# A change to a kernel

A Trainium2 kernel in raw Bass for eight cores. Each change is traced through the code before it is run; then its result is given, and at the end why.

## The inputs

From the reference program:

~~~python
kernel_name = 'mk_seq_postln_d1_jaxref_1024_fc5a3f'
def setup_inputs(seed: int = 0):
    np.random.seed(seed)
    _w = jnp.asarray
    def _L0_attn_setup():
        import jax, jax.numpy as jnp
        import numpy as np
        NUM_HEADS = 16
        key = jax.random.key(seed)
        ks = jax.random.split(key, 9)
        B, L, D = (8, 1024, 1024)
        H, dk, dv = (NUM_HEADS, 64, 64)
        s = 0.02
        return {'x': jax.random.normal(ks[0], (B, L, D), dtype=jnp.float32), 'Wq': jax.random.normal(ks[1], (D, H * dk), dtype=jnp.float32) * s, 'bq': jax.random.normal(ks[2], (H * dk,), dtype=jnp.float32) * s, 'Wk': jax.random.normal(ks[3], (D, H * dk), dtype=jnp.float32) * s, 'bk': jax.random.normal(ks[4], (H * dk,), dtype=jnp.float32) * s, 'Wv': jax.random.normal(ks[5], (D, H * dv), dtype=jnp.float32) * s, 'bv': jax.random.normal(ks[6], (H * dv,), dtype=jnp.float32) * s, 'Wo': jax.random.normal(ks[7], (H * dv, D), dtype=jnp.float32) * s, 'bo': jax.random.normal(ks[8], (D,), dtype=jnp.float32) * s}
    _L0_attn_in = _L0_attn_setup()
    def _L0_ffn_setup():
        import jax, jax.numpy as jnp
        import numpy as np
        EPS = 1e-05
        def _quantize(W):
            gamma = jnp.mean(jnp.abs(W))
            return jnp.clip(jnp.round(W / (gamma + EPS)), -1.0, 1.0)
        key = jax.random.key(seed)
        k_x, k_w1, k_b1, k_w2, k_b2 = jax.random.split(key, 5)
        n_embd = 1024
        d_ff = 4 * n_embd
        B, S = (4, 4096)
        bound1 = 1.0 / np.sqrt(n_embd)
        bound2 = 1.0 / np.sqrt(d_ff)
        x = jax.random.normal(k_x, (B, S, n_embd), dtype=jnp.float32)
        W1 = jax.random.uniform(k_w1, (d_ff, n_embd), jnp.float32, -bound1, bound1)
        b1 = jax.random.uniform(k_b1, (d_ff,), jnp.float32, -bound1, bound1)
        W2 = jax.random.uniform(k_w2, (n_embd, d_ff), jnp.float32, -bound2, bound2)
        b2 = jax.random.uniform(k_b2, (n_embd,), jnp.float32, -bound2, bound2)
        return {'x': x, 'W1': W1, 'b1': b1, 'W2': W2, 'b2': b2}
    _L0_ffn_in = _L0_ffn_setup()
    _d = {
        "L0_attn_x": _L0_attn_in["x"],
        "L0_attn_Wq": _L0_attn_in["Wq"],
        "L0_attn_bq": _L0_attn_in["bq"],
        "L0_attn_Wk": _L0_attn_in["Wk"],
        "L0_attn_bk": _L0_attn_in["bk"],
        "L0_attn_Wv": _L0_attn_in["Wv"],
        "L0_attn_bv": _L0_attn_in["bv"],
        "L0_attn_Wo": _L0_attn_in["Wo"],
        "L0_attn_bo": _L0_attn_in["bo"],
        "L0_ffn_W1": _L0_ffn_in["W1"],
        "L0_ffn_b1": _L0_ffn_in["b1"],
        "L0_ffn_W2": _L0_ffn_in["W2"],
        "L0_ffn_b2": _L0_ffn_in["b2"],
    }
    _x0 = _d["L0_attn_x"]
    _d["L0_attn_x"] = jax.random.normal(jax.random.fold_in(jax.random.key(seed), 1), (2, 8192, 1024), dtype=_x0.dtype)
    del _x0
    return _d
~~~

## The kernel

This version passes the check below. Parts that the changes do not touch are left out, as marked.

~~~python
import numpy as np
import concourse.bass as bass
import concourse.mybir as mybir
from concourse.bass_utils import run_bass_kernel_spmd
from contextlib import ExitStack
F32 = mybir.dt.float32
BF16 = mybir.dt.bfloat16
AF = mybir.ActivationFunctionType
ALU = mybir.AluOpType
AX = mybir.AxisListType
AP = bass.AP
NB = 4
NP = 8
STEPS = 64
HSTEPS = NP * STEPS
TOTAL = NB * HSTEPS
DRAIN = 3
PTR = 10
QR = 3
WR = 6
CR = 4
OR = 4
O_AT = 28
SOFT_SCALE = float(2.0 ** -10)
LN_EPS = 1e-5
QN = 4096 * 1024
RECS = 8
X_LAG = 30
NORM_LAG = 3
EARLY = 3
LN_GAP = 13
RATE = 3.22
EXP_SLOTS = 4.2
PAUSE = 8
def slots_of(group):
    return {"f2": 64, "s": 1}.get(group[0], 16)
def ffn_groups(h, first=0):
    return ([("o", h, t) for t in range(first, 4)] + [("f1", h, i) for i in range(16)]
            + [("f2", h, i) for i in range(4)])
PRO = ([("k", 0, m) for m in range(4)] + [("q", 0, 0)] + [("v", 0, f) for f in range(4)])
WSUM = {("v", 1, 3): ("s", 0, 0), ("q", 2, 1): ("s", 0, 1)}
ATT = ([("q", 0, m) for m in range(1, 4)] + [("k", h, m) for h in range(1, 4) for m in range(4)]
       + [("v", h, f) for h in range(1, 4) for f in range(4)]
       + [("q", h, m) for h in range(1, 4) for m in range(4)]
       + [g for h in range(3) for g in ffn_groups(h)] + [("o", NB - 1, t) for t in range(EARLY)])
ATT = [x for g in ATT for x in ([g, WSUM[g]] if g in WSUM else [g])]
E1 = 8
TAIL = ([("e1", NB - 1, i) for i in range(E1 // 2)] + [("o", NB - 1, 3)]
        + [("e1", NB - 1, i) for i in range(E1 // 2, E1)] + [("f1", NB - 1, i) for i in range(E1, 16)]
        + [("g1", NB - 1, i) for i in range(E1)] + [("f2", NB - 1, i) for i in range(4)])
HIDDEN = {"e1": (0, 384), "f1": (0, 512), "g1": (384, 512)}
GROUPS = PRO + ATT + TAIL
GIDX = {g: i for i, g in enumerate(GROUPS)}
NPRO, NATT = len(PRO), len(PRO) + len(ATT)
UNITS = [(p, g, (b + i) % 2, odd) for p in range(NB * NP) for b in range(16) for i in range(2)
         for g in (2 * b, 2 * b + 1) for odd in range(2)]
def value_count(p, g):
    return 64 * p + 4 * (g // 2) + 3 + g % 2
def is_switch(group, k):
    return k % 8 == 4 if group[0] == "f2" else k == 8
def plan():
    due, after = [0.0] * len(UNITS), TOTAL + 2.0
    for u in reversed(range(len(UNITS))):
        p, g, _, _ = UNITS[u]
        due[u] = min(STEPS * p + 2 * g + PTR - 2 + 0.67, after)
        after = due[u] - (2.3 if u % 128 == 0 else 0.34)
    rows, at, sums = [], {}, {}
    clock, last_exp, exp_before = 0.0, 0.0, 0.0
    u, value_free = 0, 0.0
    G, k, filler_free, filler_step = NPRO, 0, 0.0, 1
    credit = 0.0
    for s in range(TOTAL + DRAIN):
        row, kind = [], ""
        if s < TOTAL:
            clock = max(clock, exp_before + 0.5) + 1
            exp_before, last_exp = last_exp, max(last_exp, clock + 1.2) + EXP_SLOTS
            credit = min(credit + RATE, 4.5)
        else:
            credit = 99.0
        while credit >= 1:
            value = (u < len(UNITS) and s >= STEPS * UNITS[u][0] + 2 * UNITS[u][1] + 3 and clock >= value_free
                     and not (kind == "value" and u % 8 == 4))
            fill = s < TOTAL and G < NATT and s >= filler_step and clock >= filler_free
            if fill:
                switch = is_switch(GROUPS[G], k)
                if kind == "fill" and switch:
                    fill = False
                if k == slots_of(GROUPS[G]) - 1 and (clock < value_free or u % 128 > 120):
                    fill = False
            if value and (not fill or due[u] <= s + len(row) / 3):
                row.append(UNITS[u])
                kind = "value"
                u += 1
                if u % 128 == 0:
                    value_free = clock + 1 + PAUSE
                    sums[u // 128 - 1] = s
            elif fill:
                row.append(G)
                kind = "fill"
                at.setdefault(G, []).append(s)
                k += 1
                if k == slots_of(GROUPS[G]):
                    G, k, filler_free = G + 1, 0, clock + 1 + PAUSE
                    name, h, i = GROUPS[G]
                    if name == "o":
                        filler_step = HSTEPS * h + STEPS * (2 * i + 2) + O_AT
                        if h > 0:
                            filler_step = max(filler_step, at[GIDX["f2", h - 1, i // 2 * 2 + 1]][-1] + X_LAG)
# ... lines 109 to 117 left out
SLOTS, FILL_AT, SUMS_AT = plan()
ENDS = {FILL_AT[G][-1]: G for G in range(NPRO, NATT)}
SUMS_TAKEN = {s: p for p, s in SUMS_AT.items()}
NORM_OF = {next((t for t in range(s + NORM_LAG, s + NORM_LAG + 3) if t in SUMS_TAKEN), s + NORM_LAG): G
           for s, G in ENDS.items()}
def bank(G):
    if G < NPRO:
        return G % 3, G - 3
    if G < NATT:
        return 0, (G - 1 if G > NPRO else 6)
    i = G - NATT
    return i % 3, (G - 3 if i >= 3 else G - 1 if i == 0 else -1)
BY_ACT = {G for G in range(NATT, len(GROUPS)) if GROUPS[G][0] in HIDDEN}
TAKEN = {G: 2 * sum(1 for k in range(G) if (k in BY_ACT) == (G in BY_ACT)) for G in range(len(GROUPS))}
def side_plan():
    ends, taken = set(ENDS), set(SUMS_AT.values())
    norm, prep = {}, {}
    def is_free(s, long):
        near = (s - 1, s, s + 1, s + 2) if long else (s - 1, s, s + 1)
        return not (s in norm or any(n in ends or n in taken for n in near))
# ... lines 138 to 141 left out
                s += 1
            norm[s] = (p, k)
            s += 1
    s = 6
    for i in range(128):
        while not is_free(s, i >= 64) or i >= 64 and s + 1 in norm:
            s += 1
# ... lines 149 to 151 left out
NORM, PREP = side_plan()
NORMED = {p: s for s, (p, k) in NORM.items() if k == RECS + 1}
assert all(NORMED[NP * h + 2 * t + 1] < FILL_AT[GIDX["o", h, t]][0] for _, h, t in ATT if _ == "o")
QUANT_AT = {i - 64: s for s, i in PREP.items() if i >= 64}
SUMMED = {i // 32: s for s, i in PREP.items() if i in (31, 63)}
assert all(SUMMED[w] + 4 < FILL_AT[GIDX["s", 0, w]][0] < QUANT_AT[32 * w] for w in range(2))
CHUNKS = [c for G, (kind, h, i) in enumerate(GROUPS)
          for c in ([(G, i, True)] if kind in HIDDEN else
                    [(G, 16 + (i % 2) * 8 + k, k == 7) for k in range(8)] if kind == "f2" else [])]
CHUNK = {}
for number, (G, _, _) in enumerate(CHUNKS):
    CHUNK.setdefault(G, number)
CHUNK_INC = [sum(1 for _, _, last in CHUNKS[:c + 1] if not last) for c in range(len(CHUNKS))]
def chunk_use(c, last):
    at, i = FILL_AT[CHUNKS[c][0]], CHUNKS[c][1]
    return at[15 * last] if i < 16 else at[i % 8 * 8 + 7 * last]
assert all(QUANT_AT[2 * c + 1] + 10 < chunk_use(c, 0) for c in range(32))
STAGED = [g for g in PRO + ATT if g[0] == "q" or (g[0] in "kv" and g[1] >= 1)]
SIDX = {g: i for i, g in enumerate(STAGED)}
def staged_count(n, ring):
    return sum(32 if STAGED[k][0] == "q" else 16 for k in range(n + 1) if k % ring == n % ring)
SR = 3
KV_AT = 26
def build_nc():
    nc = bass.Bass("TRN2", target_bir_lowering=False)
    def dram(name, shape, dtype=F32, kind="ExternalInput"):
        return nc.dram_tensor(name, shape, dtype, kind=kind)
    xh = dram("x", [2048, 1024])
    xth = dram("xT", [NB, 128, 4096])
    wh = {k: dram(n, [128, 8192]) for k, n in (("q", "Wq"), ("k", "Wk"), ("v", "Wv"))}
# ... lines 182 to 192 left out
    def alloc(name, shape, dtype):
        at = off[0]
        nbytes = shape[-1] * (2 if dtype == BF16 else 4)
        off[0] = at + ((nbytes + 31) // 32) * 32
        assert off[0] <= 229344, f"sbuf overflow at {name}: {off[0]}"
        return nc.alloc_sbuf_tensor_at(name, shape, dtype, offset=at)
    K = alloc("K", [128, 4096], BF16)
    V = alloc("V", [128, 8192], BF16)
    Q = alloc("Q", [128, QR * 1024], BF16)
    PT = alloc("PT", [128, PTR * 1024], BF16)
# ... lines 203 to 226 left out
    W = {"k": alloc("Wk_sb", [128, 8192], BF16), "v": alloc("Wv_sb", [128, 8192], BF16)}
    C0 = off[0]
    W["q"] = alloc("Wq_sb", [128, 8192], BF16)
    xT = [alloc(f"xT{i}", [128, 4096], BF16) for i in range(3)]
    bk_bc = alloc("bk_bc", [128, 1024], F32)
    bq_bc = alloc("bq_bc", [128, 1024], F32)
    off[0] = A0
    Wo = alloc("Wo_sb", [128, 8192], BF16)
# ... lines 235 to 240 left out
    with ExitStack() as es:
        E = es.enter_context
        psS = E(nc.psum_tensor("psS", [128, 2048], F32))
        psO = E(nc.psum_tensor("psO", [128, 1024], F32))
        psF = E(nc.psum_tensor("psF", [128, 1024], F32))
        def sem(name):
            return E(nc.semaphore(name))
        sW = {k: sem(f"sW{k}") for k in "kqvo"}
        sXT = [sem(f"sXT{i}") for i in range(3)]
        sBias, sBias2 = sem("sBias"), sem("sBias2")
        sStg = [sem(f"sStg{i}") for i in range(SR)]
        sQ = [sem(f"sQ{i}") for i in range(QR)]
# ... lines 253 to 260 left out
        pS, pV, pF, pW, pX = sem("pS"), sem("pV"), sem("pF"), sem("pW"), sem("pX")
        pT = sem("pT")
        aExp, aEv = sem("aExp"), sem("aEv")
        vInit, vEv, vO, vRec, vMul = sem("vInit"), sem("vEv"), sem("vO"), sem("vRec"), sem("vMul")
# ... lines 265 to 267 left out
        blk = E(nc.Block())
        def out_banks(G):
            i = bank(G)[0]
            if i == 0:
                return psF[:, 0:512], psF[:, 512:1024]
            at = (i - 1) * 1024
            return psS[:, at:at + 512], psS[:, at + 512:at + 1024]
        @blk.gpsimd
        def _(e):
            def load_xt(h):
                e.dma_start(xT[h % 3][:, :], AP(xth, h * 524288, [[4096, 128], [1, 4096]])
                            ).then_inc(sXT[h % 3], 16)
            def load_w(k):
                e.dma_start(W[k][:, :], wh[k].ap()[:, :]).then_inc(sW[k], 16)
            e.memset(mhalf[:, :], -0.5).then_inc(gInit, 1)
            load_xt(0)
            load_w("k")
            load_w("q")
            load_w("v")
            load_xt(1)
            load_xt(2)
            def load_x1(h, t):
                if h > 0:
                    e.wait_ge(sY[t], 16 * h)
                e.dma_start(x1[:, t * 1024:t * 1024 + 1024],
                            AP(xh, (h * 512 + t * 128) * 1024, [[1024, 128], [1, 1024]])).then_inc(sX1[t], 16)
            def add_bo(h, t):
                e.wait_ge(sX1[t], 16 * (h + 1))
                e.tensor_tensor(x1[:, t * 1024:t * 1024 + 1024], x1[:, t * 1024:t * 1024 + 1024],
                                bo_bc[:, :], ALU.add).then_inc(gBo, 1)
            def add_b2(h, t):
                e.wait_ge(vLn1, 4 * h + t + 1)
                e.tensor_tensor(x1[:, t * 1024:t * 1024 + 1024], x1[:, t * 1024:t * 1024 + 1024],
                                b2_bc[:, :], ALU.add).then_inc(gB2, 1)
            def inverse_std(t, n):
                inverse[0] += 1
                e.wait_ge(vMv, inverse[0])
                if inverse[0] > 1:
                    e.wait_ge(gRstd, inverse[0] - 1)
                e.tensor_scalar(vareps[:, 0:n], AP(mv, 2 * t + 1, [[8, 128], [2, n]]), LN_EPS, None, ALU.add
                                ).then_inc(gVar, 1)
                e.wait_ge(gVar, inverse[0])
                e.tensor_tensor(rstd[:, t:t + n], vareps[:, 0:n], mhalf[:, 0:n], ALU.pow).then_inc(gRstd, 1)
# ... lines 311 to 313 left out
            for s in range(TOTAL):
# ... lines 315 to 318 left out
                if s in ENDS:
                    kind, h, i = GROUPS[ENDS[s]]
                    if (kind, h, i) == ("q", 0, 3):
                        e.wait_ge(pF, ENDS[s] + 1)
                        load_xt(3)
                    if kind == "v" and 4 * (h - 1) + i < 8:
                        m = 4 * (h - 1) + i
                        if m == 0:
                            e.wait_ge(pF, GIDX["k", 3, 3] + 1)
                        e.dma_start(Wo[:, m * 1024:m * 1024 + 1024],
                                    AP(woh, m * 131072, [[1024, 128], [1, 1024]])).then_inc(sW["o"], 16)
                    if kind == "q" and h == 1:
                        load_x1(0, i)
# ... lines 332 to 350 left out
        def _(e):
            e.dma_start(bk_bc[:, :], AP(bkh, 0, [[0, 128], [1, 1024]])).then_inc(sBias, 16)
            e.dma_start(bq_bc[:, :], AP(bqh, 0, [[0, 128], [1, 1024]])).then_inc(sBias, 16)
            e.dma_start(bvc[:, :], bvh.ap()[:, :]).then_inc(sBias, 16)
            e.dma_start(b1c[:, :], b1h.ap()[:, :]).then_inc(sBias, 16)
            def store_stage(G):
                kind, h, m = GROUPS[G]
                e.wait_ge(vEv, 2 * G + 2)
                n = SIDX[kind, h, m]
                at = (n % SR) * 1024
                if kind == "v":
                    e.dma_start(AP(vsh, (8 * h + 2 * m) * 65536, [[512, 128], [65536, 2], [1, 512]]),
                                stg[:, at:at + 1024]).then_inc(sStg[n % SR], 16)
                    return
                if kind == "k":
                    e.dma_start(AP(ksh, (4 * h + m) * 131072, [[1024, 128], [1, 1024]]),
                                stg[:, at:at + 1024]).then_inc(sStg[n % SR], 16)
                    return
                for par in range(2):
                    e.dma_start(AP(qsh, (8 * h + 2 * m + par) * 65536, [[1024, 64], [1, 1024]]),
                                stg[64 * par:64 * par + 64, at:at + 1024]).then_inc(sStg[n % SR], 16)
            def load_q(p):
                h, j = p // NP, p % NP
                n = SIDX["q", h, j // 2]
                e.wait_ge(sStg[n % SR], staged_count(n, SR))
                if p >= QR:
                    e.wait_ge(pS, STEPS * (p - QR + 1))
                for par in range(2):
                    e.dma_start(Q[64 * par:64 * par + 64, (p % QR) * 1024:(p % QR) * 1024 + 1024],
                                AP(qsh, (8 * h + j) * 65536, [[1024, 64], [1, 1024]])).then_inc(sQ[p % QR], 16)
# ... lines 381 to 394 left out
            def load_chunk(c):
# ... lines 396 to 401 left out
                else:
                    e.wait_ge(pF, GIDX["q", 3, 3] + 1)
                i = CHUNKS[c][1]
                if i < 16:
# ... lines 406 to 410 left out
            def prep_load(i):
                if i >= CR:
                    e.wait_ge(vPrep, i - CR + 1)
                src = w1h if i % 64 < 32 else w2h
                e.dma_start(Wch[:, (i % CR) * 1024:(i % CR) * 1024 + 1024],
                            AP(src, (i % 32) * 131072, [[1024, 128], [1, 1024]])
                            ).then_inc(sWch[i % CR], 16)
            def prep_store(i):
                e.wait_ge(vPrep, i + 1)
                dst = wq1h if i % 64 < 32 else wq2h
                e.dma_start(AP(dst, (i % 32) * 131072, [[1024, 128], [1, 1024]]),
                            qout[:, (i % OR) * 1024:(i % OR) * 1024 + 1024]).then_inc(sQw[i % OR], 16)
            def transpose_x1(h, t):
                e.wait_ge(vX1bf, 4 * h + t + 1)
                e.dma_start_transpose(AP(x1T, t * 128, [[4096, 128], [512, 8], [1, 128]]),
                                      x1bf[t % 2][:, :]).then_inc(sX1T[t % 2], 16)
            def store_y(h, t):
                e.wait_ge(vY, 4 * h + t + 1)
                e.dma_start(AP(yh, (h * 512 + t * 128) * 1024, [[1024, 128], [1, 1024]]),
                            x1[:, t * 1024:t * 1024 + 1024]).then_inc(sY[t], 16)
            store_stage(GIDX["q", 0, 0])
            load_q(0)
            load_q(1)
            e.wait_ge(pS, 1)
            e.dma_start(bo_bc[:, :], AP(boh, 0, [[0, 128], [1, 1024]])).then_inc(sBias2, 16)
            e.dma_start(b2_bc[:, :], AP(b2h, 0, [[0, 128], [1, 1024]])).then_inc(sBias2, 16)
            for i in range(CR):
                prep_load(i)
            chunk = 0
            for s in range(TOTAL):
                if s in ENDS:
                    G = ENDS[s]
# ... lines 443 to 482 left out
            for t in (2, 3):
                for half in range(2):
                    e.wait_ge(vY, 4 * NB - 1 + (t - 2) * 2 + half)
                    e.dma_start(AP(yh, ((NB - 1) * 512 + t * 128) * 1024 + half * 512, [[1024, 128], [1, 512]]),
                                x1[:, t * 1024 + half * 512:t * 1024 + half * 512 + 512]).then_inc(sY[t], 16)
            for t in range(4):
                e.wait_ge(sY[t], 16 * NB + (16 if t >= 2 else 0))
        @blk.tensor
        def _(e):
            def group_wait(G, second):
                prev = bank(G)[1]
                if prev >= 0:
                    e.wait_ge(aEv if prev in BY_ACT else vEv, TAKEN[prev] + 1 + second)
            def proj_operands(G, tile, kc, lo, hi):
                kind, h, i = GROUPS[G]
                w, x = W[kind], xT[h % 3]
                if kind == "v":
                    at = kc * 1024 + (2 * i + tile) * 128
                    return w[lo:hi, at:at + 128], x[lo:hi, kc * 512:kc * 512 + 512]
                at = kc * 1024 + tile * 512
                return x[lo:hi, kc * 512 + i * 128:kc * 512 + i * 128 + 128], w[lo:hi, at:at + 512]
            def out_operands(G, tile, m, lo, hi):
                t, at = GROUPS[G][2], m * 1024 + tile * 512
                return A2[lo:hi, m * 512 + t * 128:m * 512 + t * 128 + 128], Wo[lo:hi, at:at + 512]
            def ffn1_operands(G, tile, kc, lo, hi):
                first, end = HIDDEN[GROUPS[G][0]]
                at = tile * 1024 + kc * 128
                return (ring[CHUNK[G] % WR][lo:hi, at:at + 128],
                        x1T[lo:hi, kc * 512 + first:kc * 512 + end])
            def ffn2_operands(G, tile, oc, lo, hi):
                _, h, i = GROUPS[G]
                c = CHUNK[G] + oc // 4
                at = oc * 512 + (i // 2 * 2 + tile) * 128
                return hT[lo:hi, at:at + 128], ring[c % WR][lo:hi, (oc % 4) * 512:(oc % 4) * 512 + 512]
            def sum_operands(G, tile, kc, lo, hi):
                w = GROUPS[G][2]
                return ones[lo:hi, :], gacc[lo:hi, w:w + 1]
            OPERANDS = {"s": sum_operands, "k": proj_operands, "q": proj_operands, "v": proj_operands, "o": out_operands,
                        "e1": ffn1_operands, "f1": ffn1_operands, "g1": ffn1_operands, "f2": ffn2_operands}
            def group_inputs(G):
                kind, h, i = GROUPS[G]
                if kind in "kqv" and (i == 0 or G == NPRO):
                    e.wait_ge(sXT[h % 3], 16 * (h // 3 + 1))
                    e.wait_ge(sW[kind], 16)
                if kind == "s":
                    e.wait_ge(vGacc, i + 1)
                if kind == "o":
                    if i == 0:
                        e.wait_ge(sW["o"], 16 * 8)
                    e.wait_ge(vMul, 2 * (NP * h + 2 * i + 2))
                if kind in HIDDEN:
                    if i == 0 or (kind, h, i) == ("f1", NB - 1, E1):
                        e.wait_ge(sX1T[0], 32 * (h + 1))
                        e.wait_ge(sX1T[1], 32 * (h + 1) - (16 if kind == "e1" else 0))
                    c = CHUNK[G]
                    e.wait_ge(sRing[c % WR], 16 * (c // WR + 1))
                if kind == "f2" and i == 0:
                    e.wait_ge(aEv if G - 1 in BY_ACT else vEv, TAKEN[G - 1] + 2)
            def chunk_input(G, oc):
                c = CHUNK[G] + oc // 4
                e.wait_ge(sRing[c % WR], 16 * (c // WR + 1))
            switches = [0]
            def filler_slots(G):
                kind = GROUPS[G][0]
                n = slots_of(GROUPS[G])
                X, Y = out_banks(G)
                def one(tile, kc, upper, out):
                    lo = 64 * upper
                    st, mv_ = OPERANDS[kind](G, tile, kc, lo, lo + 64)
                    first = k == 0
                    return e.matmul(out[:, 0:1] if kind == "s" else out, st, mv_, start=first, stop=(k == n - 1), tile_position=(lo, 0))
# ... lines 554 to 582 left out
            def whole_group(G):
                kind = GROUPS[G][0]
                n = slots_of(GROUPS[G]) // 2
                X, Y = out_banks(G)
                group_inputs(G)
                for kc in range(n):
# ... lines 589 to 596 left out
                    if kc == n - 1:
                        mm.then_inc(pF, 1)
                    elif kind == "f2" and kc % 4 == 3:
                        mm.then_inc(pW, 1)
            def last_group(G):
                order = [(0, 0), (0, 1)] + [x for k in range(6) for x in ((0, k + 2), (1, k))] + [(1, 6), (1, 7)]
                X, Y = out_banks(G)
                group_inputs(G)
                for tile, c in order:
# ... lines 606 to 612 left out
                    if c == 7:
                        mm.then_inc(pF if tile else pT, 1)
                    elif tile == 1:
                        mm.then_inc(pW, 1)
            def filler():
                for G in range(NPRO, NATT):
                    yield from filler_slots(G)
            def scores(s):
                p, r = s // STEPS, s % STEPS
                h, g, half = p // NP, r // 2, r % 2
                if r == 0:
                    e.wait_ge(sQ[p % QR], 32 * (p // QR + 1))
                if p % NP == 0 and h >= 1 and r % 16 == 0:
                    e.wait_ge(sK[r // 16], 16 * h)
                if s == 0:
                    e.wait_ge(vEv, 2 * NPRO)
                at, q = (s % 2) * 1024, (p % QR) * 1024 + half * 512
                mm = e.matmul(psS[:, at:at + 512], K[0:64, g * 128:g * 128 + 128], Q[0:64, q:q + 512],
                              start=True, stop=True, tile_position=(0, 0))
                if s >= 2:
                    mm._wait_ge(aExp, s - 1)
                e.matmul(psS[:, at + 512:at + 1024], K[64:128, g * 128:g * 128 + 128], Q[64:128, q:q + 512],
                         start=True, stop=True, tile_position=(64, 0)).then_inc(pS, 1)
            side_now, done_units = [0], [0]
            def values(s, p, g, side, odd):
                h, m, fb, first = p // NP, g // 8, g % 8, side == g // 2 % 2
                if g == 0 and first and odd == 0 and p >= 1:
                    e.wait_ge(vO, p)
                if p % NP == 0 and h >= 1 and fb == 0 and first and odd == 0:
                    e.wait_ge(sV[m], 32 * h)
                if s >= TOTAL:
                    e.wait_ge(aExp, STEPS * p + 2 * g + 2)
                v = ((2 * m + odd) * 8 + fb) * 128
                def one(half, upper):
                    lo, at = 64 * upper, ((STEPS * p + 2 * g + half) % PTR) * 1024 + odd * 512
                    return e.matmul(psO[:, half * 512:half * 512 + 512], V[lo:lo + 64, v:v + 128],
                                    PT[lo:lo + 64, at:at + 512], start=(g == 0 and first and odd == 0),
                                    stop=(g == 31 and not first and odd == 1), tile_position=(lo, 0))
                mm = one(0, side)
                if side != side_now[0]:
                    mm._wait_ge(pV, done_units[0])
                    side_now[0] = side
                last = one(1, 1 - side)
                if odd == 1:
                    last.then_inc(pV, 1)
                    done_units[0] += 1
# ... lines 659 to 675 left out
        def _(e):
            e.wait_ge(vInit, 1)
            e.activation(warm[0:1, 8:16], warm[0:1, 0:8], AF.Exp)
            for s in range(TOTAL):
                if s >= PTR and s % 2 == 0:
                    e.wait_ge(pV, value_count((s - PTR) // STEPS, (s - PTR) % STEPS // 2))
                e.activation(PT[:, (s % PTR) * 1024:(s % PTR) * 1024 + 1024],
                             psS[:, (s % 2) * 1024:(s % 2) * 1024 + 1024], AF.Exp, scale=SOFT_SCALE
                             )._wait_ge(pS, s + 1).then_inc(aExp, 1)
            for G in range(NATT, len(GROUPS)):
                if G in BY_ACT:
                    kind, _, i = GROUPS[G]
                    first, end = HIDDEN[kind]
                    e.wait_ge(pF, G + 1)
                    for tile, ps in enumerate(out_banks(G)):
                        oc = 2 * i + tile
# ... lines 692 to 694 left out
        def _(e):
            own = [0]
            def done(ins):
                own[0] += 1
                ins.then_inc(vOwn, 1)
                e.wait_ge(vOwn, own[0])
            e.memset(warm[0:1, 0:8], 0.0).then_inc(vInit, 1)
            e.memset(ones[:, :], 1.0)
            e.memset(AP(V, 64, [[8192, 128], [128, 64], [1, 64]]), 1.0)
            def threshold(G, w):
                X, Y = out_banks(G)
                e.wait_ge(pF, G + 1)
                e.tensor_copy(gsum[:, w:w + 1], X[:, 0:1]).then_inc(vEv, 1)
                e.wait_ge(vEv, TAKEN[G] + 1)
                e.tensor_tensor(gsum[:, w:w + 1], Y[:, 0:1], gsum[:, w:w + 1], ALU.add).then_inc(vEv, 1)
                e.wait_ge(vEv, TAKEN[G] + 2)
                c1, c2 = 0.5 / QN, 0.5 * LN_EPS
                e.tensor_scalar(thr[:, 2 * w:2 * w + 1], gsum[:, w:w + 1], c1, c2, ALU.mult, ALU.add)
                done(e.tensor_scalar(thr[:, 2 * w + 1:2 * w + 2], gsum[:, w:w + 1], -c1, -c2, ALU.mult, ALU.add))
            def evacuate(G):
                kind, h, i = GROUPS[G]
                if kind == "s":
                    threshold(G, i)
                    return
                X, Y = out_banks(G)
                e.wait_ge(pF, G + 1)
                for tile, ps in enumerate((X, Y)):
                    if kind in "kqv":
                        n, at = SIDX.get((kind, h, i)), i * 1024 + tile * 512
                        if n is None:
                            dst = (K[:, at:at + 512] if kind == "k" else
                                   AP(V, (2 * i + tile) * 128, [[8192, 128], [1024, 8], [1, 64]]))
                        else:
                            if n >= SR and tile == 0:
                                e.wait_ge(sStg[n % SR], staged_count(n - SR, SR))
                            dst = stg[:, (n % SR) * 1024 + tile * 512:(n % SR) * 1024 + tile * 512 + 512]
                        if kind == "v":
                            ins = e.tensor_scalar(dst, ps, bvc[:, 2 * i + tile:2 * i + tile + 1], None, ALU.add)
                        else:
                            bias = bk_bc if kind == "k" else bq_bc
                            ins = e.tensor_tensor(dst, ps, bias[:, tile * 512:tile * 512 + 512], ALU.add)
                    elif kind == "o":
                        if tile == 0:
                            e.wait_ge(gBo, 4 * h + i + 1)
                        at = i * 1024 + tile * 512
                        ins = e.tensor_tensor(x1[:, at:at + 512], ps, x1[:, at:at + 512], ALU.add)
                    elif kind == "f1":
                        oc = 2 * i + tile
                        ins = e.tensor_scalar(hT[:, oc * 512:oc * 512 + 512], ps, b1c[:, oc:oc + 1], 0.0,
                                              ALU.add, ALU.max)
                    else:
                        t = i // 2 * 2 + tile
                        if i % 2 == 0:
                            e.wait_ge(gB2, 4 * h + t + 1)
                        at = t * 1024 + (i % 2) * 512
                        ins = e.tensor_tensor(x1[:, at:at + 512], ps, x1[:, at:at + 512], ALU.add)
                    ins.then_inc(vEv, 1)
                if kind == "o":
                    half_moments(G, i, 0)
                    half_moments(G, i, 1)
                    moments((i,))
                if kind == "f2":
                    half_moments(G, i // 2 * 2, i % 2)
                    half_moments(G, i // 2 * 2 + 1, i % 2)
                    if i % 2 == 1:
                        moments((i - 1, i))
            def half_moments(G, t, half):
                e.wait_ge(vEv, TAKEN[G] + 1 + (half if GROUPS[G][0] == "o" else t % 2))
                if half == 0 and moved[0] > 0:
                    e.wait_ge(vMv, moved[0])
                at = t * 1024 + half * 512
                e.bn_stats(stats[:, t * 12 + half * 6:t * 12 + half * 6 + 6], x1[:, at:at + 512]).then_inc(vSt, 1)
                halves[0] += 1
            def moments(tiles):
                e.wait_ge(vSt, halves[0])
                for t in tiles:
                    ins = e.bn_aggr(mv[:, 2 * t:2 * t + 2], stats[:, t * 12:t * 12 + 12])
                ins.then_inc(vMv, 1)
                moved[0] += 1
                e.wait_ge(vMv, moved[0])
            moved, halves, normed = [0], [0], [0]
            def norm1(h, t):
                normed[0] += 1
                e.wait_ge(gRstd, normed[0])
                k = 2 * h + t // 2
                if k >= 1:
                    e.wait_ge(sX1T[t % 2], 16 * k)
                x = x1[:, t * 1024:t * 1024 + 1024]
                e.tensor_scalar(x1bf[t % 2][:, :], x, mv[:, 2 * t:2 * t + 1], rstd[:, t:t + 1],
                                ALU.subtract, ALU.mult).then_inc(vX1bf, 1)
                e.wait_ge(vX1bf, 4 * h + t + 1)
                e.tensor_scalar(x, x, mv[:, 2 * t:2 * t + 1], rstd[:, t:t + 1],
                                ALU.subtract, ALU.mult).then_inc(vLn1, 1)
            def norm2(h, t):
                if t % 2 == 0:
                    normed[0] += 1
                e.wait_ge(gRstd, normed[0])
                x = x1[:, t * 1024:t * 1024 + 1024]
                e.tensor_scalar(x, x, mv[:, 2 * t:2 * t + 1], rstd[:, t:t + 1],
                                ALU.subtract, ALU.mult).then_inc(vY, 1)
            def normalize(G):
                kind, h, i = GROUPS[G]
                if kind == "o":
                    norm1(h, i)
                elif kind == "f2" and i % 2 == 1:
                    norm2(h, i - 1)
                    norm2(h, i)
# ... lines 802 to 820 left out
            def take_sums(p):
                e.wait_ge(pV, STEPS * (p + 1))
                if p >= 1:
                    e.wait_ge(vMul, 2 * p)
                e.tensor_copy(o_sb[:, 0:512], psO[:, 0:512])
                e.tensor_copy(o_sb[:, 512:1024], psO[:, 512:1024]).then_inc(vO, 1)
            def invert(p, k):
                last = p == NB * NP - 1
                if k == 0:
                    e.wait_ge(pV if last else vO, 64 * (p + 1) if last else p + 1)
                if last and k == 0:
                    e.wait_ge(vMul, 2 * p)
                c = k * (1024 // RECS)
                sums = psO if last else o_sb
                e.reciprocal(rec[:, c:c + 1024 // RECS], sums[64:128, c:c + 1024 // RECS]).then_inc(vRec, 1)
            def divide(p, par):
                if par == 0:
                    e.wait_ge(vRec, RECS * (p + 1))
                e.tensor_tensor(AP(A2, par * 64 * 4096 + (p % NP) * 64, [[4096, 64], [512, 8], [1, 64]]),
                                AP(psO if p == NB * NP - 1 else o_sb, par, [[1024, 64], [2, 8], [16, 64]]),
                                AP(rec, par, [[1024, 64], [2, 8], [16, 64]]), ALU.mult).then_inc(vMul, 1)
            def normalize_queries(p, k):
                if k < RECS:
                    invert(p, k)
                else:
                    divide(p, k - RECS)
# ... lines 847 to 870 left out
            G = len(GROUPS) - 1
            for t, ps, ready, count in ((2, out_banks(G)[0], pT, 1), (3, out_banks(G)[1], pF, G + 1)):
                at = t * 1024 + 512
                e.wait_ge(ready, count)
                e.tensor_tensor(x1[:, at:at + 512], ps, x1[:, at:at + 512], ALU.add).then_inc(vEv, 1)
                half_moments(G, t, 1)
                moments((t,))
# ... lines 878 to 884 left out
ENDS_OF = {GROUPS[G]: s for s, G in ENDS.items()}
def kernel(L0_attn_x, L0_attn_Wq, L0_attn_bq, L0_attn_Wk, L0_attn_bk,
           L0_attn_Wv, L0_attn_bv, L0_attn_Wo, L0_attn_bo,
           L0_ffn_W1, L0_ffn_b1, L0_ffn_W2, L0_ffn_b2):
    def f32(a):
        return np.ascontiguousarray(np.asarray(a, dtype=np.float32))
    def rows(w):
        return f32(f32(w).reshape(8, 128, 1024).transpose(1, 0, 2).reshape(128, 8192))
    x = f32(L0_attn_x).reshape(16384, 1024)
    com = dict(
        Wq=rows(L0_attn_Wq), Wk=rows(L0_attn_Wk), Wv=rows(L0_attn_Wv), Wo=f32(f32(L0_attn_Wo).reshape(8, 128, 1024)),
        bq=f32(L0_attn_bq), bk=f32(L0_attn_bk), bo=f32(L0_attn_bo), b2=f32(L0_ffn_b2),
        bv=f32(f32(L0_attn_bv).reshape(8, 128).T), b1=f32(f32(L0_ffn_b1).reshape(32, 128).T),
        W1=f32(f32(L0_ffn_W1).reshape(32, 128, 8, 128).transpose(0, 3, 2, 1).reshape(32, 128, 1024)),
# ... lines 899 to 910 left out
~~~

## The check

Each version is built for the chip and then run in the instruction-level simulator with its race detector on. The run must end, and the outputs must be finite and agree with the reference within bounds. A version can fail by a data race, a semaphore race, a deadlock, NaN or inf, wrong values, a read of memory that it has not written, or a refusal by the build. The simulator fills memory that was never written with NaN and refuses most reads of bytes that still belong to an earlier tile. The race detector takes semaphore waits and drains, with what follows from them, as order. Queue order serves between TensorE's matmuls and transposes, except in the row-tile case below; on another engine it does not order a compute instruction's write after an earlier compute instruction's read, whatever the distance. It also counts as data races, when nothing orders them, two engines on one PSUM bank and 32-partition quadrant, reads included; two matmuls from different row tiles of one tiling mode into one bank and quadrant; and two Pool instructions in which different Q7 cores both read or both write the same 16 partitions, the cores being counted from each operand's start partition. A wait on an engine's compute instruction covers its earlier compute instructions. Most reads of SBUF or PSUM bytes last written under another tensor's name are refused, padding included.

## Change 1, to the kernel above

~~~diff
--- before.py
+++ after.py
@@ -1,3 +1,4 @@
+import math
 import numpy as np
 import concourse.bass as bass
 import concourse.mybir as mybir
@@ -29,17 +30,21 @@
 NORM_LAG = 3
 EARLY = 3
 LN_GAP = 13
-RATE = 3.22
+URGENT_RATE = 4.0
+RATE = 3.26
 EXP_SLOTS = 4.2
+PREP_AT = 30
 PAUSE = 8
 def slots_of(group):
     return {"f2": 64, "s": 1}.get(group[0], 16)
 def ffn_groups(h, first=0):
     return ([("o", h, t) for t in range(first, 4)] + [("f1", h, i) for i in range(16)]
             + [("f2", h, i) for i in range(4)])
-PRO = ([("k", 0, m) for m in range(4)] + [("q", 0, 0)] + [("v", 0, f) for f in range(4)])
+PRO = [("q", 0, 0), ("v", 0, 0), ("kh", 0, 0), ("kh", 0, 1)]
+URGENT = [("v", 0, 1), ("kh", 0, 2), ("kh", 0, 3), ("v", 0, 2), ("v", 0, 3)]
+LANDED = {("v", 0, 1): 2, ("kh", 0, 2): 11, ("v", 0, 2): 15, ("v", 0, 3): 20}
 WSUM = {("v", 1, 3): ("s", 0, 0), ("q", 2, 1): ("s", 0, 1)}
-ATT = ([("q", 0, m) for m in range(1, 4)] + [("k", h, m) for h in range(1, 4) for m in range(4)]
+ATT = (URGENT + [("q", 0, m) for m in range(1, 4)] + [("k", h, m) for h in range(1, 4) for m in range(4)]
        + [("v", h, f) for h in range(1, 4) for f in range(4)]
        + [("q", h, m) for h in range(1, 4) for m in range(4)]
        + [g for h in range(3) for g in ffn_groups(h)] + [("o", NB - 1, t) for t in range(EARLY)])
@@ -54,6 +59,8 @@
 NPRO, NATT = len(PRO), len(PRO) + len(ATT)
 UNITS = [(p, g, (b + i) % 2, odd) for p in range(NB * NP) for b in range(16) for i in range(2)
          for g in (2 * b, 2 * b + 1) for odd in range(2)]
+def key_chunk(p, g):
+    return (g % 4, g // 4) if p == 0 else (g // 8, g % 8)
 def value_count(p, g):
     return 64 * p + 4 * (g // 2) + 3 + g % 2
 def is_switch(group, k):
@@ -67,19 +74,23 @@
     rows, at, sums = [], {}, {}
     clock, last_exp, exp_before = 0.0, 0.0, 0.0
     u, value_free = 0, 0.0
-    G, k, filler_free, filler_step = NPRO, 0, 0.0, 1
-    credit = 0.0
+    G, k, filler_free, filler_step = NPRO, 0, 0.0, LANDED[GROUPS[NPRO]]
+    taken = {GIDX["v", 0, 0]: 0.0}
+    credit, since = 0.0, 0
     for s in range(TOTAL + DRAIN):
-        row, kind = [], ""
+        row, kind, since = [], "", since + 1
         if s < TOTAL:
             clock = max(clock, exp_before + 0.5) + 1
             exp_before, last_exp = last_exp, max(last_exp, clock + 1.2) + EXP_SLOTS
-            credit = min(credit + RATE, 4.5)
+            assert s < STEPS // 2 or GIDX["kh", 0, 3] in taken and clock >= taken[GIDX["kh", 0, 3]]
+            credit = min(credit + (URGENT_RATE if GROUPS[G] in URGENT else RATE), 4.5)
         else:
             credit = 99.0
         while credit >= 1:
             value = (u < len(UNITS) and s >= STEPS * UNITS[u][0] + 2 * UNITS[u][1] + 3 and clock >= value_free
-                     and not (kind == "value" and u % 8 == 4))
+                     and not (u % 8 == 4 and since == 0))
+            if value and UNITS[u][0] == 0:
+                value = clock >= taken.get(GIDX["v", 0, key_chunk(0, UNITS[u][1])[1] // 2], math.inf)
             fill = s < TOTAL and G < NATT and s >= filler_step and clock >= filler_free
             if fill:
                 switch = is_switch(GROUPS[G], k)
@@ -87,21 +98,24 @@
                     fill = False
                 if k == slots_of(GROUPS[G]) - 1 and (clock < value_free or u % 128 > 120):
                     fill = False
-            if value and (not fill or due[u] <= s + len(row) / 3):
+            late = 1.0 if u % 8 == 4 and since < 2 else 0.0
+            if value and (not fill or due[u] + late <= s + len(row) / 3):
                 row.append(UNITS[u])
-                kind = "value"
+                kind, since = "value", 0
                 u += 1
                 if u % 128 == 0:
                     value_free = clock + 1 + PAUSE
                     sums[u // 128 - 1] = s
             elif fill:
                 row.append(G)
-                kind = "fill"
+                kind, since = "fill", since + 1
                 at.setdefault(G, []).append(s)
                 k += 1
                 if k == slots_of(GROUPS[G]):
-                    G, k, filler_free = G + 1, 0, clock + 1 + PAUSE
+                    taken[G] = clock + 1 + PAUSE
+                    G, k, filler_free = G + 1, 0, taken[G]
                     name, h, i = GROUPS[G]
+                    filler_step = max(filler_step, LANDED.get(GROUPS[G], 0))
                     if name == "o":
                         filler_step = HSTEPS * h + STEPS * (2 * i + 2) + O_AT
                         if h > 0:
@@ -124,7 +138,7 @@
     if G < NPRO:
         return G % 3, G - 3
     if G < NATT:
-        return 0, (G - 1 if G > NPRO else 6)
+        return 0, G - 1
     i = G - NATT
     return i % 3, (G - 3 if i >= 3 else G - 1 if i == 0 else -1)
 BY_ACT = {G for G in range(NATT, len(GROUPS)) if GROUPS[G][0] in HIDDEN}
@@ -142,7 +156,7 @@
                 s += 1
             norm[s] = (p, k)
             s += 1
-    s = 6
+    s = PREP_AT
     for i in range(128):
         while not is_free(s, i >= 64) or i >= 64 and s + 1 in norm:
             s += 1
@@ -166,7 +180,7 @@
     at, i = FILL_AT[CHUNKS[c][0]], CHUNKS[c][1]
     return at[15 * last] if i < 16 else at[i % 8 * 8 + 7 * last]
 assert all(QUANT_AT[2 * c + 1] + 10 < chunk_use(c, 0) for c in range(32))
-STAGED = [g for g in PRO + ATT if g[0] == "q" or (g[0] in "kv" and g[1] >= 1)]
+STAGED = [g for g in ATT if g[0] == "q" or (g[0] in "kv" and g[1] >= 1)]
 SIDX = {g: i for i, g in enumerate(STAGED)}
 def staged_count(n, ring):
     return sum(32 if STAGED[k][0] == "q" else 16 for k in range(n + 1) if k % ring == n % ring)
@@ -245,7 +259,8 @@
         psF = E(nc.psum_tensor("psF", [128, 1024], F32))
         def sem(name):
             return E(nc.semaphore(name))
-        sW = {k: sem(f"sW{k}") for k in "kqvo"}
+        sW = {k: sem(f"sW{k}") for k in "qo"}
+        sWk, sWv = [sem(f"sWk{i}") for i in range(2)], [sem(f"sWv{i}") for i in range(4)]
         sXT = [sem(f"sXT{i}") for i in range(3)]
         sBias, sBias2 = sem("sBias"), sem("sBias2")
         sStg = [sem(f"sStg{i}") for i in range(SR)]
@@ -277,13 +292,17 @@
             def load_xt(h):
                 e.dma_start(xT[h % 3][:, :], AP(xth, h * 524288, [[4096, 128], [1, 4096]])
                             ).then_inc(sXT[h % 3], 16)
-            def load_w(k):
-                e.dma_start(W[k][:, :], wh[k].ap()[:, :]).then_inc(sW[k], 16)
+            def load_cols(k, first, n, landed):
+                e.dma_start(W[k][:, first:first + n], AP(wh[k], first, [[8192, 128], [1, n]])).then_inc(landed, 16)
             e.memset(mhalf[:, :], -0.5).then_inc(gInit, 1)
             load_xt(0)
-            load_w("k")
-            load_w("q")
-            load_w("v")
+            load_cols("q", 0, 8192, sW["q"])
+            load_cols("v", 0, 2048, sWv[0])
+            load_cols("k", 0, 4096, sWk[0])
+            load_cols("v", 2048, 2048, sWv[1])
+            load_cols("k", 4096, 4096, sWk[1])
+            load_cols("v", 4096, 2048, sWv[2])
+            load_cols("v", 6144, 2048, sWv[3])
             load_xt(1)
             load_xt(2)
             def load_x1(h, t):
@@ -321,7 +340,7 @@
                     if (kind, h, i) == ("q", 0, 3):
                         e.wait_ge(pF, ENDS[s] + 1)
                         load_xt(3)
-                    if kind == "v" and 4 * (h - 1) + i < 8:
+                    if kind == "v" and h >= 1 and 4 * (h - 1) + i < 8:
                         m = 4 * (h - 1) + i
                         if m == 0:
                             e.wait_ge(pF, GIDX["k", 3, 3] + 1)
@@ -428,10 +447,7 @@
                 e.wait_ge(vY, 4 * h + t + 1)
                 e.dma_start(AP(yh, (h * 512 + t * 128) * 1024, [[1024, 128], [1, 1024]]),
                             x1[:, t * 1024:t * 1024 + 1024]).then_inc(sY[t], 16)
-            store_stage(GIDX["q", 0, 0])
-            load_q(0)
-            load_q(1)
-            e.wait_ge(pS, 1)
+            e.wait_ge(pS, PREP_AT - 6)
             e.dma_start(bo_bc[:, :], AP(boh, 0, [[0, 128], [1, 1024]])).then_inc(sBias2, 16)
             e.dma_start(b2_bc[:, :], AP(b2h, 0, [[0, 128], [1, 1024]])).then_inc(sBias2, 16)
             for i in range(CR):
@@ -495,12 +511,13 @@
                     e.wait_ge(aEv if prev in BY_ACT else vEv, TAKEN[prev] + 1 + second)
             def proj_operands(G, tile, kc, lo, hi):
                 kind, h, i = GROUPS[G]
-                w, x = W[kind], xT[h % 3]
+                w, x = W[kind[0]], xT[h % 3]
                 if kind == "v":
-                    at = kc * 1024 + (2 * i + tile) * 128
+                    at = i * 2048 + kc * 256 + tile * 128
                     return w[lo:hi, at:at + 128], x[lo:hi, kc * 512:kc * 512 + 512]
-                at = kc * 1024 + tile * 512
-                return x[lo:hi, kc * 512 + i * 128:kc * 512 + i * 128 + 128], w[lo:hi, at:at + 512]
+                half, m = (i // 2, i % 2 * 2 + tile) if kind == "kh" else (tile, i)
+                at = half * 4096 + kc * 512
+                return x[lo:hi, kc * 512 + m * 128:kc * 512 + m * 128 + 128], w[lo:hi, at:at + 512]
             def out_operands(G, tile, m, lo, hi):
                 t, at = GROUPS[G][2], m * 1024 + tile * 512
                 return A2[lo:hi, m * 512 + t * 128:m * 512 + t * 128 + 128], Wo[lo:hi, at:at + 512]
@@ -517,13 +534,18 @@
             def sum_operands(G, tile, kc, lo, hi):
                 w = GROUPS[G][2]
                 return ones[lo:hi, :], gacc[lo:hi, w:w + 1]
-            OPERANDS = {"s": sum_operands, "k": proj_operands, "q": proj_operands, "v": proj_operands, "o": out_operands,
+            OPERANDS = {"s": sum_operands, "k": proj_operands, "kh": proj_operands, "q": proj_operands, "v": proj_operands, "o": out_operands,
                         "e1": ffn1_operands, "f1": ffn1_operands, "g1": ffn1_operands, "f2": ffn2_operands}
             def group_inputs(G):
                 kind, h, i = GROUPS[G]
-                if kind in "kqv" and (i == 0 or G == NPRO):
+                if kind in "kqv" and i == 0:
                     e.wait_ge(sXT[h % 3], 16 * (h // 3 + 1))
-                    e.wait_ge(sW[kind], 16)
+                if kind == "q" and G == 0:
+                    e.wait_ge(sW["q"], 16)
+                if kind == "kh" and i % 2 == 0:
+                    e.wait_ge(sWk[i // 2], 16)
+                if kind == "v" and h == 0:
+                    e.wait_ge(sWv[i], 16)
                 if kind == "s":
                     e.wait_ge(vGacc, i + 1)
                 if kind == "o":
@@ -620,22 +642,29 @@
             def scores(s):
                 p, r = s // STEPS, s % STEPS
                 h, g, half = p // NP, r // 2, r % 2
-                if r == 0:
-                    e.wait_ge(sQ[p % QR], 32 * (p // QR + 1))
+                if r == 0 and p >= 2:
+                    e.wait_ge(sQ[p % QR], 32 * (p // QR + (p % QR == 2)))
                 if p % NP == 0 and h >= 1 and r % 16 == 0:
                     e.wait_ge(sK[r // 16], 16 * h)
-                if s == 0:
-                    e.wait_ge(vEv, 2 * NPRO)
+                if s in (0, 4):
+                    e.wait_ge(vEv, TAKEN[GIDX["kh", 0, s // 4]] + 2)
+                if s == STEPS // 2:
+                    e.wait_ge(vEv, TAKEN[GIDX["kh", 0, 3]] + 2)
+                m, fb = key_chunk(p, g)
+                k = m * 1024 + fb * 128
                 at, q = (s % 2) * 1024, (p % QR) * 1024 + half * 512
-                mm = e.matmul(psS[:, at:at + 512], K[0:64, g * 128:g * 128 + 128], Q[0:64, q:q + 512],
+                mm = e.matmul(psS[:, at:at + 512], K[0:64, k:k + 128], Q[0:64, q:q + 512],
                               start=True, stop=True, tile_position=(0, 0))
                 if s >= 2:
                     mm._wait_ge(aExp, s - 1)
-                e.matmul(psS[:, at + 512:at + 1024], K[64:128, g * 128:g * 128 + 128], Q[64:128, q:q + 512],
+                e.matmul(psS[:, at + 512:at + 1024], K[64:128, k:k + 128], Q[64:128, q:q + 512],
                          start=True, stop=True, tile_position=(64, 0)).then_inc(pS, 1)
             side_now, done_units = [0], [0]
             def values(s, p, g, side, odd):
-                h, m, fb, first = p // NP, g // 8, g % 8, side == g // 2 % 2
+                h, first = p // NP, side == g // 2 % 2
+                m, fb = key_chunk(p, g)
+                if p == 0 and g % 8 == 0 and first and odd == 0:
+                    e.wait_ge(vEv, TAKEN[GIDX["v", 0, g // 8]] + 2)
                 if g == 0 and first and odd == 0 and p >= 1:
                     e.wait_ge(vO, p)
                 if p % NP == 0 and h >= 1 and fb == 0 and first and odd == 0:
@@ -711,15 +740,31 @@
                 c1, c2 = 0.5 / QN, 0.5 * LN_EPS
                 e.tensor_scalar(thr[:, 2 * w:2 * w + 1], gsum[:, w:w + 1], c1, c2, ALU.mult, ALU.add)
                 done(e.tensor_scalar(thr[:, 2 * w + 1:2 * w + 2], gsum[:, w:w + 1], -c1, -c2, ALU.mult, ALU.add))
+            def first_queries(G):
+                e.wait_ge(pF, G + 1)
+                for p in range(2):
+                    lo = 64 * p
+                    for tile, ps in enumerate(out_banks(G)):
+                        at = p * 1024 + tile * 512
+                        for half in (0, 64):
+                            ins = e.tensor_tensor(Q[half:half + 64, at:at + 512], ps[lo:lo + 64, :],
+                                                  bq_bc[lo:lo + 64, tile * 512:tile * 512 + 512], ALU.add)
+                    ins.then_inc(vEv, 1)
             def evacuate(G):
                 kind, h, i = GROUPS[G]
                 if kind == "s":
                     threshold(G, i)
                     return
+                if G == 0:
+                    first_queries(G)
+                    return
                 X, Y = out_banks(G)
                 e.wait_ge(pF, G + 1)
                 for tile, ps in enumerate((X, Y)):
-                    if kind in "kqv":
+                    if kind == "kh":
+                        at = (i % 2 * 2 + tile) * 1024 + i // 2 * 512
+                        ins = e.tensor_tensor(K[:, at:at + 512], ps, bk_bc[:, i // 2 * 512:i // 2 * 512 + 512], ALU.add)
+                    elif kind in "kqv":
                         n, at = SIDX.get((kind, h, i)), i * 1024 + tile * 512
                         if n is None:
                             dst = (K[:, at:at + 512] if kind == "k" else
@@ -888,11 +933,11 @@
            L0_ffn_W1, L0_ffn_b1, L0_ffn_W2, L0_ffn_b2):
     def f32(a):
         return np.ascontiguousarray(np.asarray(a, dtype=np.float32))
-    def rows(w):
-        return f32(f32(w).reshape(8, 128, 1024).transpose(1, 0, 2).reshape(128, 8192))
+    def blocks(w, n):
+        return f32(f32(w).reshape(8, 128, n, 1024 // n).transpose(1, 2, 0, 3).reshape(128, 8192))
     x = f32(L0_attn_x).reshape(16384, 1024)
     com = dict(
-        Wq=rows(L0_attn_Wq), Wk=rows(L0_attn_Wk), Wv=rows(L0_attn_Wv), Wo=f32(f32(L0_attn_Wo).reshape(8, 128, 1024)),
+        Wq=blocks(L0_attn_Wq, 2), Wk=blocks(L0_attn_Wk, 2), Wv=blocks(L0_attn_Wv, 4), Wo=f32(f32(L0_attn_Wo).reshape(8, 128, 1024)),
         bq=f32(L0_attn_bq), bk=f32(L0_attn_bk), bo=f32(L0_attn_bo), b2=f32(L0_ffn_b2),
         bv=f32(f32(L0_attn_bv).reshape(8, 128).T), b1=f32(f32(L0_ffn_b1).reshape(32, 128).T),
         W1=f32(f32(L0_ffn_W1).reshape(32, 128, 8, 128).transpose(0, 3, 2, 1).reshape(32, 128, 1024)),
~~~

### Trace

1. The diff in order:
   - Constants: `URGENT_RATE`, `RATE` 3.26, `PREP_AT`. PRO shrinks to q00, v00, kh00, kh01; `URGENT` is put at the head of ATT, with landing steps.
   - `key_chunk` reorders the key blocks of p = 0.
   - `plan()`: `taken`, `since`, `late`, an assert at step 32.
   - `bank`: the predecessor of every ATT group is G - 1. Preparation is planned from step 30 on. `STAGED` loses q00.
   - `sW` is split into `sWk[2]` and `sWv[4]`; Pool loads column blocks; `h >= 1` is added to the Wo loads.
   - Sync queue: the store and two loads of the first queries go, and `pS` is waited for at 24.
   - TensorE: `proj_operands`, `group_inputs`, `scores` and `values` change.
   - VectorE: `first_queries` writes `Q` from psF; `evacuate` gains "kh".
   - Host: `blocks` replaces `rows`.

2. Weight layout. `blocks(w, 4)` gives columns i*2048 + kc*256 + c, which matches `at = i * 2048 + kc * 256 + tile * 128`. `blocks(w, 2)` gives half*4096 + kc*512, which matches the q, k and kh reads. The loads `0, 4096`, `4096, 4096` and v's four 2048s cover 8192 columns. Indices agree for first and last (v: i=3, kc=7, tile=1 reads 8064:8192).

3. Are weights awaited? q00 waits `sXT[0]` and `sW["q"]`. `"kh" in "kqv"` is false, so kh gets its own branch: i = 0 waits `sWk[0]`, i = 2 waits `sWk[1]`. v(0,i) waits `sWv[i]`. Later heads come after these in TensorE order. Each semaphore has one 16 increment, so no count is ambiguous.

4. Keys of p = 0. g = 0,1,2,3 read m = 0..3 at fb 0. kh00 fills m 0,1 half 0; kh01 fills m 2,3 half 0. The s = 0 wait is TAKEN[2]+2 = 6, the s = 4 wait is TAKEN[3]+2 = 8, and g = 2 begins at s = 4. At s = 32, g = 16 and fb = 4 need half 1; the wait is TAKEN[6]+2 = 14, after kh02 (5) and kh03 (6). The evacuation address `(i % 2 * 2 + tile) * 1024 + i // 2 * 512` agrees.

5. Values of p = 0. fb = g//4, and v group i supplies fb 2i and 2i+1, so group g//8 is the right one. Waits fall at g = 0, 8, 16, 24 with counts 4, 10, 16, 18. In `UNITS`, g = 8, i = 0, odd = 0 comes before every other unit of its chunk. The numbers close.

6. `Q` counts. p = 0, 1 have no DMA now. p = 2 waits 32 on `sQ[2]`; p = 3 and 4 wait 32 (their slot's first load); p = 5 waits 64. The slot's overwrite by `load_q(3)` waits pS >= 64. First writer of slots 0 and 1: `first_queries`, before vEv 2, and scores(0) waits vEv 6. Rows 64p:64p+64 of group m = 0 are query block p, as `store_stage` had it, copied to both halves. This is right.

7. Legality of `first_queries`. Each instruction takes one PSUM and one SBUF input, both starting at lo, and writes SBUF at partition 0 or 64. The quadrant hang needs two SBUF tensor inputs, so it does not apply. `bq_bc` stays allocated as before.

8. Banks of the prologue. `out_banks`: G=0 is psF, G=1 psS[0:1024], G=2 psS[1024:2048], G=3 psF again. `bank(3)` gives predecessor 0. `group_wait(3, second)` waits `vEv` for TAKEN[0] + 1 + second: 1 for bank X (psF[0:512]), 2 for bank Y (psF[512:1024]). That contract needs increment 1 to mean "X is read".

9. Does increment 1 of G = 0 mean that? The ordinary evacuation loops `for tile, ps` and increments after each tile, so it does. `first_queries` loops `for p in range(2)` outside and tiles inside:
   - p = 0: X[0:64] twice, Y[0:64] twice, increment, vEv = 1.
   - p = 1: X[64:128] twice, Y[64:128] twice, increment, vEv = 2.

   At vEv = 1, VectorE has yet to read X on partitions 64 to 127.

10. Can anything else hold kh01's first matmul? It has a 128-column stationary slice `x[..., m * 128 + 128]`, so it writes all 128 partitions of X. `group_inputs` for kh01 (i = 1) waits nothing new. G = 1 and G = 2 have predecessors -2 and -1, so no `vEv` wait. `sWk[0]` and `sWv[0]` come from Pool loads, which do not follow VectorE. So the X matmul is behind vEv >= 1 only, while VectorE reads X[64:128]. This is a write after an unfinished read, and one bank and quadrant shared by two engines. The Trainium skill's page "PSUM — Partial Sum Buffer" says such simultaneous accesses raise PSUM_COLLISION. Lines 589-596 of `whole_group`, where `group_wait` is called, are left out; the printed helper and its `second` argument show the per-bank use.

11. Could the old kernel have had this? There q00 was G = 4, evacuated tile by tile, so its successor was served properly. The new p-outer order is what breaks the count.

12. Remaining places. ATT groups: `bank(4)` waits on 3, evacuated by tile. `late` shifts a due unit by one step: unit 2g may fall near step 2g+10, and scores(2g+12) is the first that needs exp 2g+10, so there is room by the printed formula. kh03 starts about step 18 and ends well before 32 by rate 4, but parts of `plan` are left out. Whether the sync loop stores only groups in `SIDX` stands in omitted lines and is not guessed.

13. Weighing. Layouts, counts and new waits close. One fault stands: in the prologue, kh01's write of psF bank X is released by the first of two increments that each cover half the partitions of both banks. It is met on every schedule before any score is computed, and the detector goes by waits, so a data race on psF is forecast. What could overturn it is an unseen full wait in `whole_group`.

Verdict before the run: it fails with a data race (chance of passing: 14 in 100).

### Result

The version failed with a data race.

~~~text
PsumBankConflict: PSUM bank conflict (core 0): PE WRITE(psF) and the earlier DVE READ(psF) both use PSUM bank 6, partitions 64-95, and nothing orders them: the earlier instruction is DVE instruction #9 and engine PE is only synchronized with DVE instructions through #7.
Prior Instruction I-23334 : DVE TensorTensor out=[dt.bfloat16@Q_45_set+197632:[[3072, 64], [1, 512]]] in=[dt.float32@psF_set+65536:[[1024, 64], [1, 512]], dt.float32@bq_bc_77_set+65536:[[1024, 64], [1, 512]]] op=AluOpType.add 
Current Instruction I-1609 :  PE Matmult out=[dt.float32@psF_set:[[1024, 128], [1, 512]]] in=[dt.bfloat16@Wk_sb_70_set:[[8192, 128], [1, 512]], dt.bfloat16@xT0_73_set+256:[[4096, 128], [1, 128]]] start_tensor_calc=True stop_tensor_calc=False tile_size=(128, 128) tile_position=(0, 0) 
~~~

## Trying a fix

Steps 8 to 10 found this fault. DVE #9 is the `first_queries` read of psF partitions 64 onward, bank 6, for p = 1, tile 0; PE is synchronized only through #7, the first increment. The repair must make that increment follow every read of X.

~~~diff
--- before.py
+++ after.py
@@ -743,7 +743,7 @@
             def first_queries(G):
                 e.wait_ge(pF, G + 1)
-                for p in range(2):
-                    lo = 64 * p
-                    for tile, ps in enumerate(out_banks(G)):
+                for tile, ps in enumerate(out_banks(G)):
+                    for p in range(2):
+                        lo = 64 * p
                         at = p * 1024 + tile * 512
                         for half in (0, 64):
~~~

With tiles outside, all four reads of X come before vEv = 1 and all four of Y before vEv = 2, so each `group_wait` for kh01 covers its whole bank. The eight writes of `Q` and the total of two increments stay, and scores(0) still waits for 6. The printed counts close; the remaining risk is a second fault in the left-out schedule or queue lines that this early stop hid. Chance of passing: 84 in 100.

The patched version passed the check.

The pass confirms that the tile-outer order frees each bank of psF correctly for kh01 and that no second fault was hidden in what the check covers; the patched version was not run on a chip. The patch cures the fault with the same eight adds and two increments. "The repair must make that increment follow every read of X" is too strong: a wait by kh01's first matmul for `vEv` 2 would serve too.

## Why change 1 failed

The count that releases a PSUM bank to the next writer must cover every read, by the evacuating engine, of the quadrants of that bank that the writer writes; kh01 writes all four. That two engines must not meet in one bank and quadrant comes from the Trainium skill's page "PSUM — Partial Sum Buffer" and from the check. Before the change, q00 was evacuated tile by tile, one increment per bank. A chip would be harmed if the two overlapped: PSUM_COLLISION and wrong reads, or an overwrite before the read (not run).

The trace in hindsight. The forecast was right. Step 9 decided it, and step 10 named the very matmul.

Step 3 has one slip: "Each semaphore has one 16 increment". It holds for `sW["q"]`, `sWk` and `sWv`. `sXT[0]`, quoted in the same step, gets a second 16 from `load_xt(3)`. That load waits for q03's `pF`, so the wait for 16 stays unambiguous.

Step 10 leaned on the left-out lines of `whole_group`. "only synchronized with DVE instructions through #7" settles that doubt: no fuller wait holds this matmul. Step 12's "starts about step 18" was an estimate from a partly printed `plan`. The pass of the patched version supports the remaining closings under the checker.

To carry over. When a new evacuation replaces one whose increments free PSUM banks one at a time, list which partitions of which bank are read before each increment, and compare that with what the next writer's count assumes.
